# Default task priorities instead of the tuned table, a new rule for PE warm-up matmuls, the inverse-root iteration moved to VectorE, and a single DMA per column-layout load

A Trainium2 kernel in Tile, reviewed for correctness before it was run.

## The reference

~~~python
import numpy as np
import jax
import jax.numpy as jnp
def _softmax(x, axis=-1):
    return jax.nn.softmax(x, axis=axis)
def _gelu(x):
    return jax.nn.gelu(x, approximate=True)
def _silu(x):
    return jax.nn.silu(x)
def _sigmoid(x):
    return jax.nn.sigmoid(x)
def _layernorm(x, axis=-1, eps=1e-5):
    m = jnp.mean(x, axis=axis, keepdims=True)
    v = jnp.var(x, axis=axis, keepdims=True)
    return (x - m) / jnp.sqrt(v + eps)
def _scatter_add(tgt, idx, src, axis=0):
    return tgt.at[idx].add(src)
def _segment_sum(src, seg, n):
    return jax.ops.segment_sum(src, seg, n)
kernel_name = 'mk_adj_preln_d1_adj_64_b566e2'
def setup_inputs(seed: int = 0):
    np.random.seed(seed)
    _w = jnp.asarray
    def _rec_inputs():
        import jax
        import jax.numpy as jnp
        _gk = jax.random.key(seed)
        x = -9.806e-05 + 1 * jax.random.normal(jax.random.fold_in(_gk, 1), (4096, 64), jnp.float32)
        _w = (1.0 + jnp.arange(4096, dtype=jnp.float32)) ** -0.5
        _w = _w / _w.mean()
        _pij = jnp.clip(0.00390625 * _w[:, None] * _w[None, :], 0.0, 1.0)
        _a = jax.random.uniform(jax.random.fold_in(_gk, 2), (4096, 4096)) < _pij
        _af = _a.astype(jnp.float32)
        adj = _af
        return x, adj
    x, adj = _rec_inputs()
    def _L0_gnn_setup():
        import jax, jax.numpy as jnp
        import numpy as np
        N, D_IN, D_OUT = (8192, 64, 64)
        MAX_NEIGH = 100
        DECAY = 0.5
        key = jax.random.key(seed)
        k1, k2, k3, k4 = jax.random.split(key, 4)
        stdv = 1.0 / np.sqrt(D_OUT)
        inputs = {'input': jax.random.normal(k1, (N, D_IN), dtype=jnp.float32), 'adj': jax.random.randint(k2, (N, N), 0, 2).astype(jnp.float32), 'weight': jax.random.uniform(k3, (D_IN, D_OUT), minval=-stdv, maxval=stdv, dtype=jnp.float32), 'bias': jax.random.uniform(k4, (D_OUT,), minval=-stdv, maxval=stdv, dtype=jnp.float32)}
        return inputs
    _L0_gnn_all = _L0_gnn_setup()
    _L0_gnn_in = {k: v for k, v in _L0_gnn_all.items() if k in ('weight', 'bias', )}
    del _L0_gnn_all
    return {
        "x": x,
        "adj": adj,
        "L0_gnn_weight": _L0_gnn_in["weight"],
        "L0_gnn_bias": _L0_gnn_in["bias"],
    }
def reference(x, adj, L0_gnn_weight, L0_gnn_bias):
    import jax
    import jax.numpy as jnp
    def _L0_gnn_ref(input, adj, weight, bias):
        import jax, jax.numpy as jnp
        import numpy as np
        N, D_IN, D_OUT = (8192, 64, 64)
        MAX_NEIGH = 100
        DECAY = 0.5
        support = input @ weight
        mask = (adj != 0).astype(support.dtype)
        rank = jnp.cumsum(mask, axis=1)
        deg = rank[:, -1:]
        k = jnp.minimum(deg, float(MAX_NEIGH))
        pos = rank - (deg - k)
        w = mask * jnp.where(pos > 0, DECAY ** (k - pos), 0.0)
        out = w @ support + bias
        return out
    h = jnp.maximum(_layernorm(x, axis=-1), 0.0)
    x = x + _L0_gnn_ref(h, adj, L0_gnn_weight, L0_gnn_bias)
    return x
~~~

## The kernel before

This version passed the check below.

~~~python
from contextlib import ExitStack
import concourse.bass as bass
import concourse.tile as tile
from concourse import mybir
from concourse.masks import make_identity
from concourse._compat import with_exitstack
F32 = mybir.dt.float32
F32R = mybir.dt.float32r
BF16 = mybir.dt.bfloat16
F16 = mybir.dt.float16
I8 = mybir.dt.int8
I32 = mybir.dt.int32
U32 = mybir.dt.uint32
U8 = mybir.dt.uint8
AF = mybir.ActivationFunctionType
ALU = mybir.AluOpType
AX = mybir.AxisListType
PE_E, DVE_E, ACT_E, POOL_E = (nc_engine for nc_engine in (
    mybir.EngineType.PE, mybir.EngineType.DVE, mybir.EngineType.Activation, mybir.EngineType.Pool))
MAX_NEIGH = 100
EPS = 1e-5
OFF = 104
SUB = 32
UNIT = 2.0 ** -9
LN2 = 0.6931471805599453
UNITS = [("rows", ((t, 0, 4), (t + 1, 0, 4))) for t in range(0, 30, 2)] + [("columns", ((30, 0, 4), (31, 0, 2), (31, 2, 4)))]
SPANS = {"rows": 8, "columns": 2}
STEP = {0: 2}
U = len(UNITS)
PIECES = [(u, i) for u, (_, pieces) in enumerate(UNITS) for i in range(len(pieces))]
LOADS = []
for u, i in PIECES:
    t, g0, g1 = UNITS[u][1][i]
    step = STEP.get(t, g1 - g0)
    LOADS += [(u, i, k, k + step) for k in range(g0, g1, step)]
DRAINS = [(g, 0, 4, True) for g in range(7)] + [(7, 0, 2, True), (7, 2, 3, True), (7, 3, 4, False)]
STORES = [(0, 0, 16), (1, 0, 12), (1, 12, 14), (1, 14, 15), (1, 15, 16)]
NA, NM, NT, NW, NV, NB = 4, 4, 4, 2, 5, 2
DUE = {
    "fetch": [-686, -126],
    "load": [724, 583, 273, 792, 448, 655, 939, 650, 1013, 730, -119, 964, 1305, 584, 218, 814, 1129, 955, 149, 993, 40,
    765, 956, 78, 684, 958, 306, 922, 424, 450, 164, 71, 1115, 730],
    "load_rest": [-204],
    "turn": [359, 315, 260, 710, 487, 222, 133, -266],
    "turned": [-185, -335, 64, -727, -1045, -251, -968, -881],
    "center": [360, -58, 207, -35],
    "square": [-87, -1268, -175, 619],
    "relu": [-239, 514, 1391, -334],
    "spread": [-680, -580, -580, 15],
    "support": [21, 24, 95, 42],
    "scale": [861, -308, -468, -124],
    "root": [844],
    "power": [174],
    "constants": [-220, -1059],
    "order_of": [1056],
    "count": [1111],
    "counted": [10],
    "first": [-514, -397, -30, -113],
    "second": [-417, 143, 783, 704],
    "convert": [482, 1025, 204, 226, 727, 309, 981, 1114, 367, 687, 1132, 1067, 867, 1749, 1371, 1701, 256, 1583, 1540,
    856, 1257, 1456, 1412, 1612, 1915, 1541, 2485, 1819, 1871, 2184, 1807, 1638, 1616, 2086],
    "flip": [-114, 308, 291, 923, 674, -114, 690, 807, -100, 831, 543, 437, 630, 1887, 1255, 1800, 979, 1228, 961, 744,
    1153, 1971, 1323, 1552, 1990, 1126, 1724, 1289, 2088, 1984, 2223, 1296, 1905, 2123],
    "totals": [-3, 552, -46, 841, 433, 189, 81, 601, 415, -464, -591, 136, 611, 1280, 503, 1008, 578, 335, 987, 424,
    685, 602, 1305, -158, 1197, 1439, 1190, 839, 1469, 919, 1061, 1251, 1091],
    "split": [761, 727, 1045, 717, 751, 769, -156, 772, 17, 1132, 865, 862, 499, 667, 955, 987, 1510, 1187, 1234, 350,
    1194, 1337, 750, 878, 1289, 1830, 1061, 1369, 1498, 1532, 1176, 1109, 1727],
    "suffix": [183, 405, -150, 111, 631, -317, 930, 770, 128, 167, 1286, 587, 1533, 512, 1005, 852, 704, 676, 956, 1751,
    1680, 1362, 1491, 577, 1388, 1268, 1495, 1814, 1765, 1130, 1431, 1709, 2042],
    "clamp": [321, 347, 443, 415, 222, 598, 567, 424, 121, 506, 857, 749, 466, 653, 638, 701, 1299, 997, 674, -57, 972,
    1295, 1419, 477, 1910, 863, 1576, 1079, 584, 801, 1235, 1277, 1913],
    "place": [-25, 778, 16, 550, 117, -32, 40, -6, 92, 41, -143, 48, 468, -231, -158, 1140, 356, 68, 498, 801, 768,
    1322, 971, 1992, 893, 1057, 834, 1829, 1233, 1823, 1881, 1472, 1293],
    "weigh": [-539, -10, 974, 122, -11, -72, 83, 150, 27, 775, 317, 129, -832, -333, -51, 636, 535, 294, 532, 123, 180,
    378, 466, -70, 639, 222, 730, 838, 795, 370, 3, 64, 752, 536, 729, 774, 139, 88, 559, 654, 785, 582, 88, 787, 1053,
    118, 807, 706, 489, 825, 591, 69, 761, 655, 427, 704, 340, 743, -9, 457, 789, 281, 1115, 479, 792, 1172, 665, 313,
    1129, 1711, 790, 1140, 1070, 953, 1054, 509, 1453, 384, 1493, 842, 315, 782, 467, 940, 983, 1433, 1265, 954, 1411,
    876, 1666, 1502, 1255, 848, 803, 1220, 1400, 1237, 1021, 1867, 1311, 858, 1342, 1376, 1740, 1425, 1760, 1471, 2210,
    1505, 1441, 1561, 1791, 1838, 1656, 2274, 2036, 1458, 1383, 852, 799, 1464, 848, 1978, 1179, 1428, 1547, 1352, 796,
    2201, 1653, 1588],
    "aggregate": [405, 292, 97, 611, -155, 1241, -31, 842, 332, 334, 1114, 914, 1063, 882, 706, 826, 632, 748, 1116,
    423, 423, 679, 89, 819, 525, 722, 392, 807, 611, 1238, 1392, -269, 1280, 824, 135, 740, 1044, 980, 682, 959, 368,
    650, 826, 977, 447, 432, 945, 564, 860, 911, 943, 1550, 795, 1481, 1191, 503, 690, 693, 824, 516, 1094, 676, 1580,
    2035, 1092, 1330, 876, 1281, 1390, 1259, 1542, 2317, 1637, 1016, 1566, 1168, 1392, 1083, 962, 1526, 1048, 1123,
    1190, 1017, 661, 1207, 2606, 1891, 1494, 1205, 1663, 1458, 782, 2062, 1503, 2022, 1500, 2071, 2003, 1841, 1219,
    1977, 1613, 827, 1835, 2025, 1748, 1355, 1745, 1953, 2096, 2431, 899, 2009, 1570, 1701, 1819, 1985, 2681, 1641,
    1109, 2260, 2265, 2409, 2272, 1848, 924, 1875],
    "drain": [64, 247, 512, 1185, 1142, 1625, 1534, 1794, 1955, 2201],
    "turn_back": [1333, 1555, 2261, 2462, 2286, 2762, 2419, 1952, 2550, 2777],
    "finish": [403, 912, 821, 1212, 1760, 2467, 1688, 2395, 2803, 2383],
    "store": [10242, 11508, 11343, 11289, 10767],
}
WAIT = 250, 60, 150, 60, 0
PE, DVE, ACT, POOL, SP = range(5)
def width(u, i):
    _, g0, g1 = UNITS[u][1][i]
    return 64 * (g1 - g0)
def offset(u, i):
    return sum(width(u, k) // 2 for k in range(i))
def tasks():
    found = {}
    def task(f, args, engine, due, hold, lag, needs, pool=None):
        if f in DUE:
            due = DUE[f][sum(k[0] == f for k in found)] / 10
        found[f, *args] = f, args, engine, due, hold, lag, needs, pool
    at, when = 6.0, {}
    for u, i in PIECES:
        at += width(u, i) * 5 / 256
        when[u, i] = at
    for r in range(2):
        task("fetch", (r,), SP, 0.5, 0, 0, [])
    def tile_of(n):
        u, i = LOADS[n][:2]
        return UNITS[u][1][i][0]
    for n in range(len(LOADS)):
        task("load", (n,), SP, n, 0, 0, [("convert", m) for m in range(n) if tile_of(m) == tile_of(n) - NA])
    task("load_rest", (), SP, 4, 0, 0, [("load", 2)])
    for h in range(2):
        for t0 in range(0, 16, 4):
            task("turn", (h, t0), PE, 0, 430, 680, [("fetch", h)], ("v", ("turned", h, t0)))
            task("turned", (h, t0), ACT, 0, 480, 640, [("turn", h, t0)])
    for n in range(4):
        task("center", (n,), PE, 1, 860, 1060, [("turned", 1, 12)], ("v", ("relu", n)))
        task("square", (n,), ACT, 1, 480, 640, [("center", n)])
        task("relu", (n,), ACT, 2, 480, 640, [("square", n)])
    for n in range(4):
        task("spread", (n,), PE, 2, 850, 1050, [("square", n)])
    for n in range(4):
        task("support", (n,), PE, 15, 890, 1090, [("relu", n), ("power",)], ("v", ("scale", n)))
        task("scale", (n,), DVE, 10, 610, 730, [("support", n), ("power",)])
    task("root", (), DVE, 3, 480, 600, [("spread", 3)])
    task("power", (), POOL, 3, 2600, 2700, [("root",)])
    task("constants", (0,), DVE, 0, 600, 650, [])
    task("constants", (1,), DVE, 6, 1700, 1750, [])
    task("order_of", (), DVE, 1, 1200, 1250, [("constants", 0)])
    task("count", (), PE, 14, 180, 360, [("order_of",)], ("v", ("counted",)))
    task("counted", (), DVE, 14, 160, 250, [("count",)])
    for i in (0, 2, 1, 3):
        task("first", (i,), ACT, 15, 520, 650, [("scale", i % 2 * 2 + 1), ("support", 3)])
        task("second", (i,), DVE, 15, 610, 740, [("first", i)])
    for n, (u, i, k0, k1) in enumerate(LOADS):
        k = k1 - k0
        due = when[u, i]
        hold = 622 * k + 20
        task("convert", (n,), DVE, due, hold, hold + 170, [("load", n)], ("b", ("flip", n)))
        hold = 268 * k + (60 if UNITS[u][0] == "rows" else 120)
        o = PIECES.index((u, i))
        task("flip", (n,), DVE, due + 2, hold, hold + 120, [("convert", n)] + ([("place", *PIECES[o - NT])] if o >= NT else []))
    for u, i in PIECES:
        kind, pieces = UNITS[u]
        due, w = when[u, i] + 3, width(u, i)
        task("totals", (u, i), PE, due, 470 * w // 512 + 95, 470 * w // 512 + 315, [("flip", n) for n, part in enumerate(LOADS) if part[:2] == (u, i)], ("t", ("split", u, i)))
        task("split", (u, i), ACT, due + 0.5, 2 * w * 833 // 1000 + 50, 2 * w * 833 // 1000 + 190, [("totals", u, i)])
        hold = (650 if kind == "rows" else 350) * w // 256
        task("suffix", (u, i), PE, due + 1, hold, hold + 220, [("split", u, i)], ("t", ("clamp", u, i)))
        task("clamp", (u, i), DVE, due + 1.5, w * 1042 // 1000 + 125, w * 1042 // 1000 + 245, [("suffix", u, i), ("counted",)])
        hold = 750 if w == 256 else 650
        task("place", (u, i), PE, due + 2, hold, hold + 220, [("clamp", u, i), ("constants", 1)], ("v", *[("weigh", u, i, j) for j in range(4)]))
        for j in range(4):
            hold = 4 * w * 833 // 1000 + 52
            needs = [("place", u, i)] + ([("second", j) for j in range(4)] if u == 1 else [])
            task("weigh", (u, i, j), ACT, due + 3 + j, hold, hold + 140, needs, ("w", ("aggregate", u, 7)) if i == j == 0 else None)
    for u, (kind, pieces) in enumerate(UNITS):
        last = len(pieces) - 1
        for k in range(8):
            needs = [("weigh", u, last, 3), ("second", k % 4)] if kind == "rows" else [("weigh", u, last, k // 2), ("second", k // 2)]
            t = pieces[0][0]
            if k == 0 and t % 4 == 0 and t:
                needs += [("drain", d) for d in range(len(DRAINS)) if DRAINS[d][0] == t // 4 - 1]
            task("aggregate", (u, k), PE, when[u, last] + 8 + k, 480, 720, needs)
    for d, (g, i0, i1, on_act) in enumerate(DRAINS):
        u = max(u for u in range(U) if any(g * 4 + i0 <= t < g * 4 + i1 for t, _, _ in UNITS[u][1]))
        due = when[u, len(UNITS[u][1]) - 1] + 15
        k = i1 - i0
        task("drain", (d,), ACT if on_act else DVE, due, 107 * k + 130 if on_act else 134 * k + 125, 107 * k + 270 if on_act else 134 * k + 250, [("aggregate", u, 7)])
        task("turn_back", (d,), PE, due + 1, 109 * k, 109 * k + 230, [("drain", d)], ("t", ("finish", d)))
        task("finish", (d,), DVE, due + 1.5, 2 * (67 * k + 130), 2 * (67 * k + 130) + 60, [("turn_back", d)])
    for s, (r, t0, t1) in enumerate(STORES):
        ends = [d for d, (g, i0, i1, _) in enumerate(DRAINS) if r * 16 + t0 < g * 4 + i1 and g * 4 + i0 < r * 16 + t1]
        task("store", (s,), SP, 1000 + s, 0, 2000, [("finish", d) for d in ends] + [("load", len(LOADS) - 1)])
    return found
SIZES = {"v": NV, "t": NB, "b": NM, "w": NW}
FREE = 1200, 3400, 4000, 5500, 800
FULL = {"place"}
def dma_ns(f, args):
    if f == "fetch":
        return 1250
    u, _, k0, k1 = LOADS[args[0]]
    return (k1 - k0) * (1288 if UNITS[u][0] == "columns" else 1224 if k1 - k0 == 4 else 1247)
def plan():
    todo, kinds = tasks(), {}
    for key, (f, args, engine, *_) in todo.items():
        kinds.setdefault((engine, f), []).append(key)
    ready, free = {None: 0}, list(FREE)
    landed, taken, order = 0, {p: [] for p in SIZES}, []
    while kinds:
        heads = []
        for kind, keys in kinds.items():
            f, args, engine, due, hold, lag, needs, pool = todo[keys[0]]
            if pool:
                needs = needs + (taken[pool[0]] + list(pool[1:]))[:-SIZES[pool[0]]][-len(pool) + 1:]
            if all(r in ready for r in needs):
                heads.append((max([free[engine]] + [ready[r] for r in needs]), due, engine, kind))
        soon, _, engine, _ = min(heads)
        _, at, kind = min((due, at, kind) for at, due, e, kind in heads if e == engine and at <= soon + WAIT[engine])
        key = kinds[kind].pop(0)
        if not kinds[kind]:
            del kinds[kind]
        f, args, _, _, hold, lag, _, pool = todo[key]
        if pool:
            taken[pool[0]] += pool[1:]
        if f in ("load", "fetch"):
            lag = max(landed - at, 2450) + dma_ns(f, args)
            landed = at + lag
        if f in FULL:
            hold, lag = hold + 95, lag + 95
        ready[key] = at + lag + 60
        free[engine] = at + hold
        order.append((at, len(order), hold, engine == PE, f, args))
    return [o[:1] + o[2:] for o in sorted(order, key=lambda o: o[:2])]
@with_exitstack
def kernel_body(
    ctx: ExitStack,
    tc: tile.TileContext,
    x: bass.AP,
    adj: bass.AP,
    weight: bass.AP,
    bias: bass.AP,
    out: bass.AP,
):
    nc = tc.nc
    P = 128
    N, D = x.shape
    B = N // P
    E = 4
    H = 2
    HB = B // H
    RT = N // P
    HT = RT // H
    TG = 4
    W = TG * P
    const = ctx.enter_context(tc.tile_pool(name="const", bufs=1))
    setup = ctx.enter_context(tc.tile_pool(name="setup", bufs=1))
    apool = ctx.enter_context(tc.tile_pool(name="apool", bufs=NA))
    bpool = ctx.enter_context(tc.tile_pool(name="bpool", bufs=NM))
    mpool = ctx.enter_context(tc.tile_pool(name="mpool", bufs=NT))
    wpool = ctx.enter_context(tc.tile_pool(name="wpool", bufs=NW))
    dpool = ctx.enter_context(tc.tile_pool(name="dpool", bufs=1))
    bhpool = ctx.enter_context(tc.tile_pool(name="bhpool", bufs=2))
    opool = ctx.enter_context(tc.tile_pool(name="opool", bufs=1))
    ps_t = ctx.enter_context(tc.tile_pool(name="ps_t", bufs=NB, space=bass.MemoryType.PSUM))
    ps_v = ctx.enter_context(tc.tile_pool(name="ps_v", bufs=NV, space=bass.MemoryType.PSUM))
    ps_a = ctx.enter_context(tc.tile_pool(name="ps_a", bufs=1, space=bass.MemoryType.PSUM))
    adj_v = adj.rearrange("(r p t) n -> p r t n", r=H, t=HT)
    out_v = out.rearrange("(r p t) d -> p r t d", r=H, t=HT)
    xr_v = x.rearrange("(r p t) d -> p r t d", r=H, t=HT)
    quarters = adj.rearrange("(r g p t) (q n) -> r t q p g n", r=H, g=E, t=HT, q=E)
    early = wpool.tile([P, 16 * W], F32R, name="wk").bitcast(F32)
    xt = early[:, 2 * B * D:3 * B * D]
    xs = early[:, :B * D].rearrange("p (b d) -> p b d", d=D)
    rx = early[:, B * D:2 * B * D].rearrange("p (b i) -> p b i", i=P)
    tiles = {}
    xr = const.tile([P, H, HT, D], F32, name="xr")
    def load(n):
        u, i, k0, k1 = LOADS[n]
        kind, pieces = UNITS[u]
        t = pieces[i][0]
        if t not in tiles:
            tiles[t] = apool.tile([P, N], F32, tag="a_sb", name="a_sb")
        if kind == "rows":
            nc.sync.dma_start(tiles[t][:, k0 * N // 4:k1 * N // 4], adj_v[:, t // HT, t % HT, k0 * N // 4:k1 * N // 4])
        else:
            to = tiles[t].rearrange("(q p) (g n) -> q p g n", q=E, g=E)
            for q in range(E):
                nc.sync.dma_start(to[q, :, k0:k1, :], quarters[t // HT, t % HT, q, :, k0:k1, :])
    def fetch(r):
        nc.sync.dma_start(xr[:, r, :, :], xr_v[:, r, :, :])
    w2 = setup.tile([P, H, D], F32, name="w2")
    bias_sb = const.tile([P, 1], F32, name="bias_sb")
    def load_rest():
        nc.sync.dma_start(bias_sb[:D], bias.rearrange("(d o) -> d o", o=1))
    junk = setup.tile([P, 2 * P], BF16, name="junk")
    nc.vector.memset(junk, 0.0)
    nc.vector.memset(w2, 0.0)
    nc.vector.memset(bias_sb, 0.0)
    for h in range(H):
        nc.scalar.dma_start(w2[h * D:(h + 1) * D, h, :], weight)
    pi = setup.tile([P, 6], I32, name="pi")
    nc.gpsimd.iota(pi[:, 0:1], pattern=[[0, 1]], base=0, channel_multiplier=1)
    bits = setup.tile([P, 5], I32, name="bits")
    for i, b in enumerate((4, 96, 3, 31, 24)):
        nc.gpsimd.memset(bits[:, i:i + 1], b)
    thr = setup.tile([P, 4, SUB], F32, name="thr")
    quarter = setup.tile([P, 4, SUB], F32, name="quarter")
    near = const.tile([P, P], F16, name="near")
    rest, far = ({k: const.tile([P, P], F16, name=f"{n}_{k}") for k in ("rows", "columns")} for n in ("rest", "far"))
    past = const.tile([P, P], F16, name="past")
    excess = const.tile([P, 1], F32, name="excess")
    for to, step in ((thr, 1), (quarter, 0)):
        nc.gpsimd.memset(to, 4096.0)
        nc.gpsimd.iota(to[:, :, 4:20], pattern=[[32, 4], [step, 16]], base=0, channel_multiplier=0,
                       allow_small_or_imprecise_dtypes=True)
    idx = setup.tile([P, 2, 4, SUB], F32, name="idx")
    nc.gpsimd.iota(idx, pattern=[[8, 2], [1, 4], [0, SUB]], base=4, channel_multiplier=0, allow_small_or_imprecise_dtypes=True)
    base = 257 * OFF + 1088 * (OFF - SUB + 1)
    fours = setup.tile([P, 2, 4], F32, name="fours")
    nc.gpsimd.iota(fours[:, 0, :], pattern=[[1, 4]], base=20, channel_multiplier=0, allow_small_or_imprecise_dtypes=True)
    for i, c in enumerate((1088 * UNIT, 2.0 ** 23 * UNIT, base * UNIT // 1, base * UNIT % 1)):
        nc.gpsimd.memset(fours[:, 1, i:i + 1], c)
    lane = setup.tile([P, 4, SUB], F32, name="lane")
    nc.gpsimd.iota(lane, pattern=[[0, 4], [1, SUB]], base=0, channel_multiplier=0, allow_small_or_imprecise_dtypes=True)
    ident = const.tile([P, P], F32, name="ident")
    make_identity(nc, ident)
    less = setup.tile([P, H, D], F32, name="less")
    nc.vector.memset(less, 0.0)
    ones = setup.tile([P, H], F32, name="ones")
    nc.vector.memset(ones, 0.0)
    for h in range(H):
        nc.vector.memset(ones[h * D:(h + 1) * D, h:h + 1], 1.0)
    for h in range(H):
        q = slice(h * D, (h + 1) * D)
        nc.vector.tensor_scalar(less[q, h, :], ident[q, q], -1.0 / D, None, op0=ALU.add)
    tri = const.tile([P, P], F16, name="tri")
    nc.gpsimd.memset(tri, 1.0)
    nc.gpsimd.affine_select(out=tri, in_=tri, compare_op=ALU.is_gt, fill=0.0, base=0,
                            pattern=[[-1, P]], channel_multiplier=1)
    nc.gpsimd.affine_select(out=tri.rearrange("p (b l) -> p b l", l=SUB), in_=tri.rearrange("p (b l) -> p b l", l=SUB),
                            compare_op=ALU.is_ge, fill=0.0, base=SUB - 1, pattern=[[SUB, 4], [0, SUB]], channel_multiplier=-1)
    nc.gpsimd.affine_select(out=tri, in_=tri, compare_op=ALU.not_equal, fill=-float(OFF), base=0,
                            pattern=[[-1, P]], channel_multiplier=1)
    band = const.tile([P, 2 * SUB - 4], F16, name="band")
    nc.gpsimd.memset(band, 0.0)
    for q in range(4):
        nc.gpsimd.memset(band[q * SUB:(q + 1) * SUB, SUB - 4 + q:SUB - 3 + q], 257.0)
    over = setup.tile([P, 1], F16, name="over")
    nc.gpsimd.memset(over, -136.0)
    pf = setup.tile([P, 6], F32, name="pf")
    row = pf[:, 4:5]
    where = const.tile([P, 2, P], F16, name="where")
    one = setup.tile([P, 1], F32, name="one")
    used = setup.tile([P, 1], F32, name="used")
    def order_of():
        sub = setup.tile([P, 4], F32, name="sub")
        nc.vector.tensor_scalar(sub[:, 2:3], pf[:, 3:4], 32.0, 1.0, op0=ALU.mult, op1=ALU.add)
        nc.vector.tensor_scalar(sub[:, 3:4], sub[:, 2:3], 1.0, None, op0=ALU.add)
        nc.vector.scalar_tensor_tensor(sub[:, 0:1], pf[:, 1:2], 2.0, sub[:, 2:3], op0=ALU.mult, op1=ALU.add)
        nc.vector.scalar_tensor_tensor(sub[:, 0:1], pf[:, 2:3], 2.0 ** -5, sub[:, 0:1], op0=ALU.mult, op1=ALU.add)
        nc.vector.tensor_scalar(sub[:, 1:2], sub[:, 0:1], 4.0, None, op0=ALU.add)
        nc.vector.tensor_scalar(sub, sub, used, -1.0, op0=ALU.mult, op1=ALU.add)
        at, at4 = (t.rearrange("p j r -> p (j r)") for t in (thr, quarter))
        nc.vector.tensor_scalar(past, at4, sub[:, 2:3], None, op0=ALU.is_lt)
        nc.vector.tensor_scalar(rest["columns"], at, sub[:, 1:2], None, op0=ALU.is_lt)
        nc.vector.tensor_scalar(far["columns"], at4, sub[:, 3:4], None, op0=ALU.is_lt)
        nc.vector.scalar_tensor_tensor(near, at, sub[:, 0:1], rest["columns"], op0=ALU.is_lt, op1=ALU.subtract)
        for to in (rest, far):
            nc.vector.tensor_sub(to["rows"], to["columns"], past)
    def constants(n):
        if n == 0:
            nc.vector.tensor_tensor(pi[:, 1:], pi[:, 0:1].to_broadcast([P, 5]), bits, op=ALU.bitwise_and)
            nc.vector.tensor_copy(pf, pi)
            nc.vector.tensor_scalar(used, pf[:, 5:6], 8.0, None, op0=ALU.is_equal)
            nc.vector.tensor_scalar(one, row, 20.0, -1.0, op0=ALU.is_ge, op1=ALU.mult)
        elif n == 1:
            col = setup.tile([P, 5], F32, name="col")
            nc.vector.scalar_tensor_tensor(col[:, :4], fours[:, 0, :], row, fours[:, 1, :], op0=ALU.is_equal, op1=ALU.mult)
            nc.vector.reduce_sum(col[:, 4:5], col[:, 1:4], axis=AX.X)
            fixed = setup.tile([P, 4, SUB], F32, name="fixed")
            nc.vector.tensor_scalar(fixed, lane, col[:, 0:1], col[:, 4:5], op0=ALU.mult, op1=ALU.add)
            row4 = setup.tile([P, 1], F32, name="row4")
            nc.vector.tensor_scalar(row4, row, -4.0, None, op0=ALU.add)
            pick = setup.tile([P, 2, P], F32, name="pick")
            idx_v = idx.rearrange("p a j l -> p a (j l)")
            nc.vector.tensor_scalar(pick, idx_v, row, 2.0 ** -8, op0=ALU.is_equal, op1=ALU.mult)
            nc.vector.scalar_tensor_tensor(pick, idx_v, row4, pick, op0=ALU.is_equal, op1=ALU.add)
            nc.vector.scalar_tensor_tensor(where, pick, 256 * UNIT,
                                           fixed.rearrange("p j l -> p (j l)").unsqueeze(1).to_broadcast([P, 2, P]),
                                           op0=ALU.mult, op1=ALU.add)
    hr = const.tile([P, B, 2, D], F32R, name="hr")
    sq = xs.rearrange("p (b s) d -> p b (s d)", s=2)
    none = ps_a.tile([P, W], F32, tag="acc", name="none")
    def warm(n):
        for i in range(n):
            nc.tensor.matmul(none[:, :2 * P], junk[:, :P], junk, start=True, stop=True)
    pxs, ns = {}, {}
    def turn(h, t0):
        pv = pxs[h, t0] = ps_v.tile([P, P, 4], F32, tag="v", name="px")
        for t in range(4):
            nc.tensor.transpose(pv[:D, :, t], xr[:, h, t0 + t, :], ident)
    def turned(h, t0):
        to = xt.rearrange("d (p t) -> d p t", t=HT)[h * D:(h + 1) * D, :, t0:t0 + 4]
        nc.scalar.activation(to, pxs.pop((h, t0))[:D], AF.Copy)
    def center(n):
        pxs[n] = ps_v.tile([P, W], F32, tag="v", name="pc")
        nc.tensor.matmul(pxs[n], less.rearrange("p h d -> p (h d)"), xt[:, n * W:(n + 1) * W], start=True, stop=True)
    def square(n):
        nc.scalar.activation(sq[:, 4 * n:4 * n + 4, :], pxs[n].rearrange("p (b l) -> p b l", b=4), AF.Square, scale=D ** -0.5)
    def relu(n):
        nc.scalar.activation(rx[:, 4 * n:4 * n + 4, :], pxs.pop(n).rearrange("p (b l) -> p b l", b=4), AF.Relu)
    def spread(n):
        if n == 0:
            pxs["var"] = ps_a.tile([P, W], F32, tag="acc", name="pd")
        for b in range(4 * n, 4 * n + 4):
            nc.tensor.matmul(pxs["var"][:, H * b:H * (b + 1)], sq[:, b, :], ones, start=True, stop=True)
    def root():
        var, ns["y"], ns["t"] = (setup.tile([P, HB, H], F32, name=n) for n in ("var", "y", "t"))
        nc.vector.tensor_scalar(var, pxs.pop("var")[:, :HB * H].rearrange("p (b h) -> p b h", h=H), EPS, 2.0 ** -76, op0=ALU.add, op1=ALU.mult)
        nc.vector.tensor_scalar(ns["y"].bitcast(I32), var.bitcast(I32), 1, None, op0=ALU.logical_shift_right)
        nc.vector.tensor_scalar(ns["y"].bitcast(I32), ns["y"].bitcast(I32), -1.0, 1597463007.0, op0=ALU.mult, op1=ALU.add)
        ns["v"] = var
    def power():
        y, t, v = ns["y"], ns["t"], ns["v"]
        nc.gpsimd.tensor_scalar(v, v, -0.5, None, op0=ALU.mult)
        for i in range(3):
            nc.gpsimd.tensor_tensor(t, y, y, op=ALU.mult)
            nc.gpsimd.tensor_tensor(t, t, v, op=ALU.mult)
            nc.gpsimd.tensor_scalar(t, t, 1.5, None, op0=ALU.add)
            nc.gpsimd.tensor_tensor(y, y, t, op=ALU.mult)
    def support(n):
        pp = pxs["s", n] = ps_v.tile([P, 4, H, D], F32, tag="v", name="pp")
        for b in range(4):
            nc.tensor.matmul(pp[:, b, :, :], rx[:, 4 * n + b, :], w2.rearrange("p h d -> p (h d)"), start=True, stop=True)
    def scale(n):
        nc.vector.tensor_mul(xs.rearrange("p (h b) d -> p b h d", h=H)[:, 4 * n:4 * n + 4, :, :], pxs.pop(("s", n)),
                             ns["y"][:, 4 * n:4 * n + 4, :].unsqueeze(3).to_broadcast([P, 4, H, D]))
    def piece(i):
        return slice(i * HB // 2, (i + 1) * HB // 2)
    def first(i):
        nc.scalar.activation(hr[:, piece(i), 0, :], xs[:, piece(i), :], AF.Copy)
    def second(i):
        nc.vector.tensor_sub(hr[:, piece(i), 1, :], xs[:, piece(i), :], hr[:, piece(i), 0, :].bitcast(F32))
    def count():
        pxs["count"] = ps_v.tile([P, W], F32, tag="v", name="pn")
        nc.tensor.matmul(pxs["count"][:, :1], near, over, start=True, stop=True)
    def counted():
        nc.vector.tensor_scalar(excess, pxs.pop("count")[:, :1], one, None, op0=ALU.add)
    masks, words, wts, accs, pts, sums8, behind, vs = {}, {}, {}, {}, {}, {}, {}, {}
    def convert(n):
        u, i, k0, k1 = LOADS[n]
        t, k = UNITS[u][1][i][0], 2 * (k1 - k0)
        words[n] = bpool.tile([P, HT // 2 * P, E], U8, name="m8")
        m_v = words[n][:, :k * P, :].rearrange("p (k q) e -> p k e q", q=P)
        a_v = tiles[t][:, k0 * N // 4:k1 * N // 4].rearrange("p (k e q) -> p k e q", e=E, q=P)
        nc.vector.tensor_scalar(m_v, a_v, 0.0, 64.0, op0=ALU.not_equal, op1=ALU.add)
    def flip(n):
        u, i, k0, k1 = LOADS[n]
        kind, pieces = UNITS[u]
        k = 2 * (k1 - k0)
        if (u, i) not in masks:
            masks[u, i] = mpool.tile([P, 4, W // 2, 2], F16, name="mt")
        to = masks[u, i].rearrange("p c i e -> p c (i e)").bitcast(F32)[:, :, :width(u, i)]
        m_v = words.pop(n).rearrange("p q e -> p (q e)").bitcast(F32)[:, :k * P].rearrange("p (k c l) -> p k c l", c=4, l=SUB)
        if kind == "rows":
            nc.vector.transpose(to.rearrange("p c (h r) -> p h c r", r=SUB)[:, 2 * k0:2 * k1], m_v)
        else:
            to = to.rearrange("p c (h g r) -> p h g c r", h=2, r=SUB)
            g0 = pieces[i][1]
            for h in range(2):
                nc.vector.transpose(to[:, h, k0 - g0:k1 - g0], m_v[:, h::2])
    def totals(u, i):
        w = width(u, i)
        tot = pts[u, i, "n"] = ps_t.tile([P, W], F32, tag="t", name="tot")
        for a in range(2):
            for c in range(4):
                nc.tensor.matmul(tot[SUB * c:SUB * (c + 1), :w], band[:, SUB - 12 - 4 * a:2 * SUB - 12 - 4 * a],
                                 masks[u, i][:, c, :w, a], start=(a == 0), stop=(a == 1), skip_group_check=True)
    def split(u, i):
        w = width(u, i)
        sums8[u, i] = dpool.tile([P, 2, W // 2], F16, name="sums8")
        nc.scalar.activation(sums8[u, i][:, :, :w], pts.pop((u, i, "n"))[:, :w].bitcast(U8).rearrange("p (i f) -> p f i", f=4)[:, :2, :],
                             AF.Copy, bias=-136.0)
    def suffix(u, i):
        kind, w = UNITS[u][0], width(u, i)
        px = pts[u, i, "s"] = ps_t.tile([P, W], F32, tag="t", name="ps")
        one8, all8 = (sums8[u, i][:, f, :w] for f in range(2))
        todo = [(px[:, :w], near, one8), (px[:, :w], rest[kind], all8)]
        n = w // SPANS[kind]
        todo += [(px[:, :w - d * n], far[kind], all8[:, d * n:]) for d in range(1, SPANS[kind])]
        if kind == "columns":
            todo += [(px[:, n:w], past, all8[:, :n])]
        for k, (o, l, m) in enumerate(todo):
            nc.tensor.matmul(o, l, m, start=(k == 0), stop=(k == len(todo) - 1), skip_group_check=True)
    def clamp(u, i):
        w = width(u, i)
        behind[u, i] = bhpool.tile([P, W // 2], F16, name="behind")
        nc.vector.tensor_scalar(behind[u, i][:, :w], pts.pop((u, i, "s"))[:, :w], excess, float(MAX_NEIGH), op0=ALU.subtract, op1=ALU.min)
    def place(u, i):
        w = width(u, i)
        for j in range(4):
            vs[u, i, j] = ps_v.tile([P, W], F32, tag="v", name="v")
        for a in range(2):
            for j in range(4):
                q = slice(SUB * j, SUB * (j + 1))
                nc.tensor.matmul(vs[u, i, j][:, a * w:(a + 1) * w], where[q, a, :], behind[u, i][q, :w],
                                 start=(a == 0), stop=False, skip_group_check=True)
        for c in range(4):
            for j in range(4):
                q = slice(SUB * j, SUB * (j + 1))
                nc.tensor.matmul(vs[u, i, j][SUB * c:SUB * (c + 1), :2 * w], tri[q, q],
                                 masks[u, i][q, c, :w, :].rearrange("p i a -> p a i"), start=False, stop=True, skip_group_check=True)
    def weigh(u, i, j):
        kind, pieces = UNITS[u]
        if u not in wts:
            wts[u] = wpool.tile([P, 16 * W], F32R, name="wk")
        w = width(u, i)
        v = vs.pop((u, i, j))[:, :2 * w].bitcast(U8).rearrange("p (x r f) -> p f x r", f=4, x=2 * SPANS[kind])[:, :2]
        if kind == "rows":
            to = wts[u].rearrange("p (s x i j r) -> p i j s x r", s=2, x=16, i=2, j=4)[:, i, j]
        else:
            at = offset(u, i)
            to = wts[u].rearrange("p (j s x n) -> p j s x n", j=4, s=2, x=4)[:, j, :, :, at:at + w // 2]
        nc.scalar.activation(to, v, AF.Exp, scale=-LN2, bias=-38.0 * LN2)
    def aggregate(u, k):
        kind, pieces = UNITS[u]
        t = pieces[0][0]
        g, at = t // TG, t % TG * P
        if g not in accs:
            accs[g] = ps_a.tile([P, W], F32, tag="acc", name="acc")
        if kind == "rows":
            wk = wts[u].rearrange("p (s a h n) -> p s a h n", s=2, a=2, h=8)
            a = k // 4
            todo = [(h * 4 + 2 * a + s, wk[:, s, a, h, :]) for h in (k % 4 * 2, k % 4 * 2 + 1) for s in range(2)]
        else:
            wk = wts[u].rearrange("p (j s a h n) -> p j s a h n", j=4, s=2, a=2, h=2)
            j, a = k // 2, k % 2
            todo = [(j * 8 + h * 4 + 2 * a + s, wk[:, j, s, a, h, :]) for h in range(2) for s in range(2)]
        for m, (b, w) in enumerate(todo):
            nc.tensor.matmul(accs[g][:, at:at + 2 * P], hr[:, b, :, :].rearrange("p s d -> p (s d)"), w, start=(k == m == 0),
                             stop=(k == 7 and m == 3), skip_group_check=True)
    sums = {}
    def drain(d):
        g, i0, i1, on_act = DRAINS[d]
        w = (i1 - i0) * P
        sums[d] = opool.tile([P, W], F32, name="acc_sb") if on_act else opool.tile([P, P], F32, name="acc_part")
        if on_act:
            nc.scalar.activation(sums[d][:, :w], accs[g][:, i0 * P:i1 * P], AF.Identity, bias=bias_sb)
        else:
            nc.vector.tensor_scalar(sums[d][:, :w], accs[g][:, i0 * P:i1 * P], bias_sb, None, op0=ALU.add)
    def turn_back(d):
        g, i0, i1, _ = DRAINS[d]
        pts["o", d] = ps_t.tile([P, TG, 2, D], F32, tag="t", name="po")
        for k in range(i1 - i0):
            nc.tensor.transpose(pts["o", d][:, k, :, :].rearrange("p s d -> p (s d)"), sums[d][:, k * P:(k + 1) * P], ident)
    def finish(d):
        g, i0, i1, _ = DRAINS[d]
        t = slice((g * TG + i0) % HT, (g * TG + i0) % HT + i1 - i0)
        o = xr[:, g * TG // HT, t, :]
        po = pts.pop(("o", d))
        nc.vector.tensor_add(o, po[:, :i1 - i0, 0, :], o)
        nc.vector.tensor_add(o, po[:, :i1 - i0, 1, :], o)
    def store(s):
        r, t0, t1 = STORES[s]
        nc.sync.dma_start(out_v[:, r, t0:t1, :], xr[:, r, t0:t1, :])
    does = {f.__name__: f for f in (
        load, fetch, load_rest, constants, order_of, count, counted, turn, turned, center, square, relu, spread, root, power,
        support, scale, first, second, convert, flip, totals, split, suffix, clamp, place, weigh, aggregate,
        drain, turn_back, finish, store)}
    end = 1200
    for at, hold, on_pe, f, args in plan():
        if on_pe:
            if end is not None and at - end > 700:
                warm(int(at - end) // 215)
            end = None if f == "spread" or end is None else at + hold
        does[f](*args)
    last = {}
    for i in nc.cur_bb.bb.instructions:
        if i.engine in (PE_E, DVE_E, ACT_E, POOL_E):
            if i.engine in last:
                tc.add_manual_dep(i, last[i.engine], mybir.DependencyInfo(
                    mybir.DependencyClass.NoSync, mybir.DependencyReason.DATA), reason="program order")
            last[i.engine] = i.name
_INS = ['x', 'adj', 'L0_gnn_weight', 'L0_gnn_bias']
_OUTS = [((4096, 64), 'float32')]
def kernel(**inputs):
    import numpy as _np
    import concourse.bacc as _bacc
    import concourse.tile as _tile
    from concourse import mybir as _mybir
    from concourse.bass_utils import run_bass_kernel_spmd as _run
    nc = _bacc.Bacc("TRN2", target_bir_lowering=False, num_devices=1)
    arrays, args = {}, []
    for name in _INS:
        a = _np.ascontiguousarray(inputs[name])
        arrays[f"in_{name}_dram"] = a
        args.append(nc.dram_tensor(f"in_{name}_dram", a.shape, _mybir.dt.from_np(a.dtype), kind="ExternalInput").ap())
    for i, (shape, dtype) in enumerate(_OUTS):
        dt = _mybir.dt.from_np(_np.dtype(dtype))
        args.append(nc.dram_tensor(f"out_{i}_dram", shape, dt, kind="ExternalOutput").ap())
    with _tile.TileContext(nc) as tc:
        kernel_body(tc, *args)
    r = _run(nc, [arrays], core_ids=[0])
    got = tuple(r.results[0][f"out_{i}_dram"] for i in range(len(_OUTS)))
    return got[0]
~~~

## The change

The change drops the tuned `DUE` table, so that `plan()` orders tasks by the formulas in `tasks()`. It moves the Newton steps of the layernorm's inverse square root from GpSimd to VectorE as three fused instructions per step. It lets `plan()` decide how many dummy matmuls precede each PE task, from the idle gap and the rows streamed in the last 3400 ns, so that the PE clock stays up. The four per-quarter loads of a column-layout tile become one DMA.

~~~diff
--- before.py
+++ after.py
@@ -35,62 +35,9 @@
     LOADS += [(u, i, k, k + step) for k in range(g0, g1, step)]
 DRAINS = [(g, 0, 4, True) for g in range(7)] + [(7, 0, 2, True), (7, 2, 3, True), (7, 3, 4, False)]
 STORES = [(0, 0, 16), (1, 0, 12), (1, 12, 14), (1, 14, 15), (1, 15, 16)]
 NA, NM, NT, NW, NV, NB = 4, 4, 4, 2, 5, 2
-DUE = {
-    "fetch": [-686, -126],
-    "load": [724, 583, 273, 792, 448, 655, 939, 650, 1013, 730, -119, 964, 1305, 584, 218, 814, 1129, 955, 149, 993, 40,
-    765, 956, 78, 684, 958, 306, 922, 424, 450, 164, 71, 1115, 730],
-    "load_rest": [-204],
-    "turn": [359, 315, 260, 710, 487, 222, 133, -266],
-    "turned": [-185, -335, 64, -727, -1045, -251, -968, -881],
-    "center": [360, -58, 207, -35],
-    "square": [-87, -1268, -175, 619],
-    "relu": [-239, 514, 1391, -334],
-    "spread": [-680, -580, -580, 15],
-    "support": [21, 24, 95, 42],
-    "scale": [861, -308, -468, -124],
-    "root": [844],
-    "power": [174],
-    "constants": [-220, -1059],
-    "order_of": [1056],
-    "count": [1111],
-    "counted": [10],
-    "first": [-514, -397, -30, -113],
-    "second": [-417, 143, 783, 704],
-    "convert": [482, 1025, 204, 226, 727, 309, 981, 1114, 367, 687, 1132, 1067, 867, 1749, 1371, 1701, 256, 1583, 1540,
-    856, 1257, 1456, 1412, 1612, 1915, 1541, 2485, 1819, 1871, 2184, 1807, 1638, 1616, 2086],
-    "flip": [-114, 308, 291, 923, 674, -114, 690, 807, -100, 831, 543, 437, 630, 1887, 1255, 1800, 979, 1228, 961, 744,
-    1153, 1971, 1323, 1552, 1990, 1126, 1724, 1289, 2088, 1984, 2223, 1296, 1905, 2123],
-    "totals": [-3, 552, -46, 841, 433, 189, 81, 601, 415, -464, -591, 136, 611, 1280, 503, 1008, 578, 335, 987, 424,
-    685, 602, 1305, -158, 1197, 1439, 1190, 839, 1469, 919, 1061, 1251, 1091],
-    "split": [761, 727, 1045, 717, 751, 769, -156, 772, 17, 1132, 865, 862, 499, 667, 955, 987, 1510, 1187, 1234, 350,
-    1194, 1337, 750, 878, 1289, 1830, 1061, 1369, 1498, 1532, 1176, 1109, 1727],
-    "suffix": [183, 405, -150, 111, 631, -317, 930, 770, 128, 167, 1286, 587, 1533, 512, 1005, 852, 704, 676, 956, 1751,
-    1680, 1362, 1491, 577, 1388, 1268, 1495, 1814, 1765, 1130, 1431, 1709, 2042],
-    "clamp": [321, 347, 443, 415, 222, 598, 567, 424, 121, 506, 857, 749, 466, 653, 638, 701, 1299, 997, 674, -57, 972,
-    1295, 1419, 477, 1910, 863, 1576, 1079, 584, 801, 1235, 1277, 1913],
-    "place": [-25, 778, 16, 550, 117, -32, 40, -6, 92, 41, -143, 48, 468, -231, -158, 1140, 356, 68, 498, 801, 768,
-    1322, 971, 1992, 893, 1057, 834, 1829, 1233, 1823, 1881, 1472, 1293],
-    "weigh": [-539, -10, 974, 122, -11, -72, 83, 150, 27, 775, 317, 129, -832, -333, -51, 636, 535, 294, 532, 123, 180,
-    378, 466, -70, 639, 222, 730, 838, 795, 370, 3, 64, 752, 536, 729, 774, 139, 88, 559, 654, 785, 582, 88, 787, 1053,
-    118, 807, 706, 489, 825, 591, 69, 761, 655, 427, 704, 340, 743, -9, 457, 789, 281, 1115, 479, 792, 1172, 665, 313,
-    1129, 1711, 790, 1140, 1070, 953, 1054, 509, 1453, 384, 1493, 842, 315, 782, 467, 940, 983, 1433, 1265, 954, 1411,
-    876, 1666, 1502, 1255, 848, 803, 1220, 1400, 1237, 1021, 1867, 1311, 858, 1342, 1376, 1740, 1425, 1760, 1471, 2210,
-    1505, 1441, 1561, 1791, 1838, 1656, 2274, 2036, 1458, 1383, 852, 799, 1464, 848, 1978, 1179, 1428, 1547, 1352, 796,
-    2201, 1653, 1588],
-    "aggregate": [405, 292, 97, 611, -155, 1241, -31, 842, 332, 334, 1114, 914, 1063, 882, 706, 826, 632, 748, 1116,
-    423, 423, 679, 89, 819, 525, 722, 392, 807, 611, 1238, 1392, -269, 1280, 824, 135, 740, 1044, 980, 682, 959, 368,
-    650, 826, 977, 447, 432, 945, 564, 860, 911, 943, 1550, 795, 1481, 1191, 503, 690, 693, 824, 516, 1094, 676, 1580,
-    2035, 1092, 1330, 876, 1281, 1390, 1259, 1542, 2317, 1637, 1016, 1566, 1168, 1392, 1083, 962, 1526, 1048, 1123,
-    1190, 1017, 661, 1207, 2606, 1891, 1494, 1205, 1663, 1458, 782, 2062, 1503, 2022, 1500, 2071, 2003, 1841, 1219,
-    1977, 1613, 827, 1835, 2025, 1748, 1355, 1745, 1953, 2096, 2431, 899, 2009, 1570, 1701, 1819, 1985, 2681, 1641,
-    1109, 2260, 2265, 2409, 2272, 1848, 924, 1875],
-    "drain": [64, 247, 512, 1185, 1142, 1625, 1534, 1794, 1955, 2201],
-    "turn_back": [1333, 1555, 2261, 2462, 2286, 2762, 2419, 1952, 2550, 2777],
-    "finish": [403, 912, 821, 1212, 1760, 2467, 1688, 2395, 2803, 2383],
-    "store": [10242, 11508, 11343, 11289, 10767],
-}
+DUE = {}
 WAIT = 250, 60, 150, 60, 0
 PE, DVE, ACT, POOL, SP = range(5)
 def width(u, i):
     _, g0, g1 = UNITS[u][1][i]
@@ -128,9 +75,9 @@
     for n in range(4):
         task("support", (n,), PE, 15, 890, 1090, [("relu", n), ("power",)], ("v", ("scale", n)))
         task("scale", (n,), DVE, 10, 610, 730, [("support", n), ("power",)])
     task("root", (), DVE, 3, 480, 600, [("spread", 3)])
-    task("power", (), POOL, 3, 2600, 2700, [("root",)])
+    task("power", (), DVE, 3, 950, 1000, [("root",)])
     task("constants", (0,), DVE, 0, 600, 650, [])
     task("constants", (1,), DVE, 6, 1700, 1750, [])
     task("order_of", (), DVE, 1, 1200, 1250, [("constants", 0)])
     task("count", (), PE, 14, 180, 360, [("order_of",)], ("v", ("counted",)))
@@ -186,8 +133,12 @@
     if f == "fetch":
         return 1250
     u, _, k0, k1 = LOADS[args[0]]
     return (k1 - k0) * (1288 if UNITS[u][0] == "columns" else 1224 if k1 - k0 == 4 else 1247)
+def rows_of(f, args):
+    w = width(*args[:2]) if f in ("totals", "suffix", "place") else 0
+    return {"turn": 512, "center": 2048, "support": 2048, "totals": 2 * w, "suffix": 5 * w, "place": 4 * w, "aggregate": 1024,
+            "turn_back": 256}.get(f, 0)
 def plan():
     todo, kinds = tasks(), {}
     for key, (f, args, engine, *_) in todo.items():
         kinds.setdefault((engine, f), []).append(key)
@@ -215,10 +166,19 @@
         if f in FULL:
             hold, lag = hold + 95, lag + 95
         ready[key] = at + lag + 60
         free[engine] = at + hold
-        order.append((at, len(order), hold, engine == PE, f, args))
-    return [o[:1] + o[2:] for o in sorted(order, key=lambda o: o[:2])]
+        order.append((at, len(order), hold, engine, f, args))
+    spent, end, result = [], 1200, []
+    for at, _, hold, engine, f, args in sorted(order):
+        idle = 0
+        if engine == PE:
+            recent = sum(rows for when, rows in spent if when > at - 3400)
+            idle = max(0, min(int((at - end) * 0.6) // 110, (3400 - recent) // 256))
+            spent += [(at, rows_of(f, args) + 256 * idle)]
+            end = at + hold
+        result.append((at, idle, f, args))
+    return result
 @with_exitstack
 def kernel_body(
     ctx: ExitStack,
     tc: tile.TileContext,
@@ -269,11 +229,10 @@
             tiles[t] = apool.tile([P, N], F32, tag="a_sb", name="a_sb")
         if kind == "rows":
             nc.sync.dma_start(tiles[t][:, k0 * N // 4:k1 * N // 4], adj_v[:, t // HT, t % HT, k0 * N // 4:k1 * N // 4])
         else:
-            to = tiles[t].rearrange("(q p) (g n) -> q p g n", q=E, g=E)
-            for q in range(E):
-                nc.sync.dma_start(to[q, :, k0:k1, :], quarters[t // HT, t % HT, q, :, k0:k1, :])
+            nc.sync.dma_start(tiles[t].rearrange("(q p) (g n) -> q p g n", q=E, g=E)[:, :, k0:k1, :],
+                              quarters[t // HT, t % HT, :, :, k0:k1, :])
     def fetch(r):
         nc.sync.dma_start(xr[:, r, :, :], xr_v[:, r, :, :])
     w2 = setup.tile([P, H, D], F32, name="w2")
     bias_sb = const.tile([P, 1], F32, name="bias_sb")
@@ -408,14 +367,12 @@
         nc.vector.tensor_scalar(ns["y"].bitcast(I32), ns["y"].bitcast(I32), -1.0, 1597463007.0, op0=ALU.mult, op1=ALU.add)
         ns["v"] = var
     def power():
         y, t, v = ns["y"], ns["t"], ns["v"]
-        nc.gpsimd.tensor_scalar(v, v, -0.5, None, op0=ALU.mult)
         for i in range(3):
-            nc.gpsimd.tensor_tensor(t, y, y, op=ALU.mult)
-            nc.gpsimd.tensor_tensor(t, t, v, op=ALU.mult)
-            nc.gpsimd.tensor_scalar(t, t, 1.5, None, op0=ALU.add)
-            nc.gpsimd.tensor_tensor(y, y, t, op=ALU.mult)
+            nc.vector.tensor_tensor(t, y, y, op=ALU.mult)
+            nc.vector.scalar_tensor_tensor(t, v, -0.5, t, op0=ALU.mult, op1=ALU.mult)
+            nc.vector.scalar_tensor_tensor(y, t, 1.5, y, op0=ALU.add, op1=ALU.mult)
     def support(n):
         pp = pxs["s", n] = ps_v.tile([P, 4, H, D], F32, tag="v", name="pp")
         for b in range(4):
             nc.tensor.matmul(pp[:, b, :, :], rx[:, 4 * n + b, :], w2.rearrange("p h d -> p (h d)"), start=True, stop=True)
@@ -553,14 +510,10 @@
     does = {f.__name__: f for f in (
         load, fetch, load_rest, constants, order_of, count, counted, turn, turned, center, square, relu, spread, root, power,
         support, scale, first, second, convert, flip, totals, split, suffix, clamp, place, weigh, aggregate,
         drain, turn_back, finish, store)}
-    end = 1200
-    for at, hold, on_pe, f, args in plan():
-        if on_pe:
-            if end is not None and at - end > 700:
-                warm(int(at - end) // 215)
-            end = None if f == "spread" or end is None else at + hold
+    for at, idle, f, args in plan():
+        warm(idle)
         does[f](*args)
     last = {}
     for i in nc.cur_bb.bb.instructions:
         if i.engine in (PE_E, DVE_E, ACT_E, POOL_E):
~~~

## The check

The check is the build for the chip, then a run in the instruction-level simulator with its race detector on. The run must end, and the outputs must be finite and agree with the reference within bounds. The ways it can end:

A. it passes
B. a data race: two accesses to the same memory (SBUF, PSUM or DRAM) that nothing orders, a PSUM bank conflict among them
C. a semaphore race: a wait that different increments can meet, or an increment or clear that is not ordered with a wait and can change what the wait sees
D. deadlock or hang: instructions wait on each other for ever, whether the build finds the cycle, the simulator stops, or the run times out
E. NaN or inf turns up in an output or on the way
F. wrong values: finite, but they differ from the reference by more than the check allows
G. a read of memory that was never written or still holds another tile's data, or an access out of bounds
H. the build refuses the kernel: no space, an operand or instruction that the hardware rules do not allow, or a check of the builder such as low-precision accumulation
I. the chip stops the program with an error

## The review, before the run

**Warm-up matmuls and the single "acc" bank (least trusted).** `warm` writes `none`, which comes from `none = ps_a.tile([P, W], F32, tag="acc", name="none")`. `ps_a` has `bufs=1`. The same tag serves `pd` (`pxs["var"]`, first written in `spread(0)`) and every `accs[g]`. PSUM has no spare bank: NB 2 + NV 5 + 1 = 8.

A tile's slot is released only after its last access. `pd` can therefore take the bank only after the last `warm` in the whole program. The old loop respected this by ending warm-up at the first spread: `end = None if f == "spread" or end is None else at + hold`. The new loop is `warm(idle)` before every task, and `plan()` has no such cut.

Whether `idle` is positive after `spread` follows from the default due values:

- `constants(1)` holds DVE from 4000 to 5700 and `order_of` follows it, so `order_of` is ready at 7010. The first turn, at 7054, is within `WAIT` 250 of that and is due before `count`, so it starts first on PE with `end = 1200`, and `idle = min(31, 13) = 13`. `none` is first written before that turn and takes the slot.
- `fetch` lands for 7054 and 8304. The turns run from 7054 to 10494, and `turned(1, 12)` is ready at 11854.
- `center(0..3)` start at 11854, 12714, 13574 and 14434. Five more warm-ups precede the first.
- `spread(0..3)` start at 15294, 16144, 16994 and 17844. PE is free at 18694.
- `totals(0,0)` runs from 18694 to 19024. Its result is ready at 19304, and `split(0,0)` is ready at 19980.
- `support` cannot fill the gap. `root` waits behind `flip(2)` on DVE until 19564, and `power` starts at 20224.
- `totals(0,1)` could start at 19744. `suffix(0,0)`, at 19980, is within `WAIT` 250 and is due earlier, so it runs next.

At `suffix(0,0)` the gap is 956 ns, which gives `int(573) // 110 = 5`. `recent` counts only the 512 rows of `totals`, because `spread` is absent from `rows_of` and the centers are older than 3400 ns. The row limit is 11, so `idle = 5`. Had `totals(0,1)` gone first, the 720 ns gap would still give 3.

Five writes to `none` are thus traced after the 16 spread matmuls into `pd`. The final loop chains every PE instruction in program order with `tc.add_manual_dep`, so these warm-ups cannot move ahead of `spread`. `spread(0)` waits for the release of `none`, the release waits for the late warm-ups, and those wait for `spread(0)`. That is a cycle over one slot, which the build's scheduler should find. Later gaps before `accs[g]` would have the same effect.

**Column DMA.** The destination is now `(q p) (g n) -> q p g n`, with partitions in two dims. The Trainium skill, "DMA: Bandwidth & Descriptors", warns that a later dim stepping whole partitions is mis-addressed. Here q steps 32 partitions over p's 32, so the pair folds into one 128-partition dim. The source needs four dims, because q and p do not merge there. A builder limit or wrong addressing is possible, but less certain than the cycle.

**`power` on DVE.** `t = y*y`, `t = (v * -0.5) * t` and `y = (t + 1.5) * y` match the old sequence. In-place operands have identical patterns, and `v` is no longer modified. Safe.

**`plan()` return value.** The sort key (`at`, index) is unique. The four-tuple matches `for at, idle, f, args in plan()`. Non-PE tasks get `idle = 0`. Safe.

**Other pools under the default order.** `plan()` still models v, t, b and w. Loads wait on converts for `NA`, flips on `place` for `NT`, and aggregates on drains. `sums8` with one buffer is only split then suffix, both in piece order. `early` shares the "wk" tag and is finished before unit 1, because `weigh` for `u == 1` needs all `second` tasks. Safe.

**Numerics and reads.** The masks, weights and bf16 `junk` operand are untouched, and `junk` is memset before use. No new uninitialised read is visible.

Chances: A 4%, B 1%, C 1%, D 84%, E 1%, F 2%, G 2%, H 4%, I 1%.

Forecast: D

## The result

The version deadlocked.

~~~text
DeadlockException: Deadlock detected!
Tile pd_296 (needed by I-297, InstMatmult from kernel.py::362) is waiting for a slot of tag 'acc' of pool 'ps_a' (bufs=1); all of that tag's slots are held by none_165.
Tile a_sb_400 (needed by I-401, InstDMACopy from kernel.py::231) is waiting for a slot of tag 'a_sb' (without tag= or offset=, a tile's tag is its name) of pool 'apool' (bufs=4); all of that tag's slots are held by a_sb_173, a_sb_175, a_sb_282, a_sb_319.
If the tiles on a line above must be live at the same time, raise bufs= for their tag or give some of them another tag.
  line 541, in kernel: with _tile.TileContext(nc) as tc:
~~~

## The repair

A later version passed the same check. Against the failing version:

~~~diff
--- before.py
+++ after.py
@@ -230,8 +230,8 @@
         if kind == "rows":
             nc.sync.dma_start(tiles[t][:, k0 * N // 4:k1 * N // 4], adj_v[:, t // HT, t % HT, k0 * N // 4:k1 * N // 4])
         else:
-            nc.sync.dma_start(tiles[t].rearrange("(q p) (g n) -> q p g n", q=E, g=E)[:, :, k0:k1, :],
-                              quarters[t // HT, t % HT, :, :, k0:k1, :])
+            for k in range(k0, k1):
+                nc.sync.dma_start(tiles[t][:, k * N // 4:(k + 1) * N // 4], quarters[t // HT, t % HT, :, :, k, :])
     def fetch(r):
         nc.sync.dma_start(xr[:, r, :, :], xr_v[:, r, :, :])
     w2 = setup.tile([P, H, D], F32, name="w2")
@@ -336,10 +336,11 @@
                                            op0=ALU.mult, op1=ALU.add)
     hr = const.tile([P, B, 2, D], F32R, name="hr")
     sq = xs.rearrange("p (b s) d -> p b (s d)", s=2)
-    none = ps_a.tile([P, W], F32, tag="acc", name="none")
+    idle = [ps_a.tile([P, W], F32, tag="acc", name="none")]
     def warm(n):
-        for i in range(n):
-            nc.tensor.matmul(none[:, :2 * P], junk[:, :P], junk, start=True, stop=True)
+        for i in range(n if idle else 0):
+            at = 0 if accs else 2 * P
+            nc.tensor.matmul(idle[0][:, at:at + 2 * P], junk[:, :P], junk, start=not accs, stop=not accs, skip_group_check=True)
     pxs, ns = {}, {}
     def turn(h, t0):
         pv = pxs[h, t0] = ps_v.tile([P, P, 4], F32, tag="v", name="px")
@@ -357,7 +358,7 @@
         nc.scalar.activation(rx[:, 4 * n:4 * n + 4, :], pxs.pop(n).rearrange("p (b l) -> p b l", b=4), AF.Relu)
     def spread(n):
         if n == 0:
-            pxs["var"] = ps_a.tile([P, W], F32, tag="acc", name="pd")
+            pxs["var"] = idle[0]
         for b in range(4 * n, 4 * n + 4):
             nc.tensor.matmul(pxs["var"][:, H * b:H * (b + 1)], sq[:, b, :], ones, start=True, stop=True)
     def root():
@@ -483,10 +484,12 @@
         for m, (b, w) in enumerate(todo):
             nc.tensor.matmul(accs[g][:, at:at + 2 * P], hr[:, b, :, :].rearrange("p s d -> p (s d)"), w, start=(k == m == 0),
                              stop=(k == 7 and m == 3), skip_group_check=True)
+        idle[:] = [accs[g]]
     sums = {}
     def drain(d):
         g, i0, i1, on_act = DRAINS[d]
         w = (i1 - i0) * P
+        idle.clear()
         sums[d] = opool.tile([P, W], F32, name="acc_sb") if on_act else opool.tile([P, P], F32, name="acc_part")
         if on_act:
             nc.scalar.activation(sums[d][:, :w], accs[g][:, i0 * P:i1 * P], AF.Identity, bias=bias_sb)
@@ -511,8 +514,8 @@
         load, fetch, load_rest, constants, order_of, count, counted, turn, turned, center, square, relu, spread, root, power,
         support, scale, first, second, convert, flip, totals, split, suffix, clamp, place, weigh, aggregate,
         drain, turn_back, finish, store)}
-    for at, idle, f, args in plan():
-        warm(idle)
+    for at, spare, f, args in plan():
+        warm(spare)
         does[f](*args)
     last = {}
     for i in nc.cur_bb.bb.instructions:
~~~

## Which parts matter

Each of these was run through the same check:

- only the part of the repair at lines 233 to 234 (from `nc.sync.dma_start(tiles[t].rearrange("(q p) (g n) -> q p g n", q=E, g=`) of the failing version: deadlocked, as before
- only the part of the repair at lines 514 to 515 (from `for at, idle, f, args in plan():`) of the failing version: deadlocked, as before
- the repair without its part at lines 233 to 234 (from `nc.sync.dma_start(tiles[t].rearrange("(q p) (g n) -> q p g n", q=E, g=`) of the failing version: was refused by the build ("ValueError: Unable to balance aps with more than 3 dims for APs a_sb_2210 and in_adj_dram with shapes [4, 128, 1, 1024] and [4, 32, 4, 1024]; aps [[131072, 4], [1024, 128], [1, 1], [1, 1024]] and [[1024, 4], [65536, 32], [2097152, 4], [1, 1024]] /   Generated at kernel.py:233 /   line 544, in kernel: with _tile.TileContext(nc) as tc:")
- the repair without its part at lines 360 to 360 (from `pxs["var"] = ps_a.tile([P, W], F32, tag="acc", name="pd")`) of the failing version: deadlocked, as before
- the repair without its part at lines 486 to 486 (from `sums = {}`) of the failing version: deadlocked ("DeadlockException: Deadlock detected! / Tile acc_548 (needed by I-549, InstMatmult from kernel.py::485) is waiting for a slot of tag 'acc' (without tag= or offset=, a tile's tag is its name) of pool 'ps_a' (bufs=1); all of that tag's slots are held by none_165. / Tile a_sb_767 (needed by I-768, InstDMACopy from kernel.py::231) is waiting for a slot of tag 'a_sb' (without tag= or offset=, a tile's tag is its name) of pool 'apool' (bufs=4); all of that tag's slots are held by a_sb_515, a_sb_546, a_sb_630, a_sb_658.")
- the repair without its part at lines 490 to 490 (from `sums[d] = opool.tile([P, W], F32, name="acc_sb") if on_act else opool.`) of the failing version: passed the check

## Why

**Cause.** The pool `ps_a` has one buffer, and three kinds of tile share its tag `"acc"`: `none`, `pd` and the accumulators `accs[g]`. In code order `none` comes first. `warm` writes it, and the hand schedule in the review puts its first write before the first turn. Next comes `pd`, first written by the matmul in `spread(0)`. The accumulators come last.

Such a slot is handed on only after the last access to the tile that holds it. `pd` can therefore start only after the last `warm` matmul of the program.

The version before stopped warming at the first spread, with `end = None if f == "spread" or end is None else at + hold`. The new `plan()` computes `idle` for every PE task, and the loop calls `warm(idle)` with no such cut. Warm-ups into `none` are then traced after `spread` as well.

**The cycle.** `none` is the holder, and it is earlier in code. `pd_296` is the waiter, needed by the matmul at line 362 in `spread`. The release of `none_165` waits for the late warm-ups. `tc.add_manual_dep` with reason "program order" chains them behind `spread` on PE, and `spread` waits for the slot. That is the first tile line of the message.

**The `a_sb` line.** It looks like a consequence. `root` on DVE needs `spread(3)`, and the DVE chain holds back every convert traced after `root`. When the run without line 486 moves the blockage to `acc_548`, the `a_sb` line moves with it, to `a_sb_767`. The message does not show why each of the four named tiles was still held.

**What the repair does.**
- Line 360, `pxs["var"] = idle[0]`, puts the variance into the tile that `warm` already holds, so `pd` no longer asks for a slot. Without it the kernel deadlocked as before. In that run line 486 already redirects warm-ups after the first `aggregate`, so warm-ups between `spread(0)` and the first `aggregate` are enough to close the cycle.
- Line 486, `idle[:] = [accs[g]]`, makes later warm-ups write the live accumulator. Without it `acc_548` waits for `none_165`, which is the same fault one tile later.
- The rewritten `warm` is meant to make the sharing harmless. Before any accumulator exists it writes columns 256 to 511, while the variance uses columns 0 to 31. Afterwards it writes products of the zeroed `junk` into columns 0 to 255 of the accumulator with `start` false, which adds zero where the written-bits are set. The second unit of a group writes columns 256 to 511, and its first matmul has `start` true. By the Trainium skill, "PSUM — Partial Sum Buffer", this clears the bits of the whole bank. A warm-up between that matmul and the drain of columns 0 to 255 would then replace the first unit's sums with zeros, so the sharing is harmless only while the schedule puts none there. The passing run gave right values under its own schedule. No run removed this part alone.

For the deadlock this is a cure and does not merely silence the check: no access to a tile remains after its successor needs the bank. `idle.clear()` in `drain` is not needed for the check, since the repair without it passed. The rename at lines 514 to 515 deadlocked alone. It keeps the loop variable from overwriting the list `idle`.

**A second fault, hidden behind the first.** Lines 233 to 234 have no part in the deadlock: with only that part repaired it deadlocked as before. With everything else repaired, the build refused the single column DMA: "Unable to balance aps with more than 3 dims". Its source has four dims, `[1024, 4], [65536, 32], [2097152, 4], [1, 1024]`. One DMA per `k` drops the third.

**Not settled.** No run shows which gaps produced the late warm-ups. Nor does any run show whether restoring the old cut at `spread`, with the DMA fix, would pass (not run). Emptying `DUE` and moving `power` to DVE both stay in the passing version, so neither is enough to cause the failure.

## On a chip

The build stops with the deadlock, so no program is produced that could harm a chip. This rests on the tool message alone. If code placed by hand put `none` and `pd` in that one bank, a warm-up after `spread` and before `root` reads would overwrite the variances in columns 0 to 31 with zeros, because it writes columns 0 to 255 with `start` true. This follows from the code and was not run.

## The review in hindsight

The forecast and the cause were right. The deciding step was to compare the old cut, `end = None if f == "spread" or end is None else at + hold`, with the new `plan()`, and then to work out a positive `idle` after the spread matmuls. The message names the same holder and waiter. The remark that later gaps before `accs[g]` would act alike is borne out by the run without line 486. The exact warm-up counts are not confirmed by any run.

One weak point concerns the column DMA. The review said "so the pair folds into one 128-partition dim". The strides allow that fold, since 131072 is 32 rows of 4096, but the builder did not print it. Its destination pattern, `[131072, 4], [1024, 128], [1, 1], [1, 1024]`, shows p merged with g, because a row of 4096 is four steps of 1024, and q left separate, as q is in the source. The review did see that the source needs four dims but left it as "A builder limit or wrong addressing is possible". Once the deadlock was gone the build refused it.

## What to carry to other kernels

When a change moves or removes the cutoff after which a helper stops touching a tile, list every later tile of the same tag and count the buffers. With `bufs=1`, one helper access traced after the next tile's first write closes a cycle if both are chained on one engine. Where PSUM has no spare bank for another buffer or tag, filler matmuls avoid this cycle if they either end before the bank is handed on or go into the tile that currently owns it. In the second case check also which columns they write and whether a `start` matmul elsewhere in the bank has cleared the written-bits since, because a filler of zeros with `start` false then overwrites a partial sum instead of adding to it. A deadlock can hide a second fault, so check merged DMAs for the number of dims that remain on each side.
